# First version of a three-layer graph-attention, MLP and layernorm kernel in raw Bass, with a software pipeline over five engines and hand-counted semaphores

A Trainium2 kernel in raw Bass, reviewed for correctness before it was run.

## The reference

~~~python
import numpy as np
import jax
import jax.numpy as jnp
def _softmax(x, axis=-1):
    return jax.nn.softmax(x, axis=axis)
def _gelu(x):
    return jax.nn.gelu(x, approximate=True)
def _silu(x):
    return jax.nn.silu(x)
def _sigmoid(x):
    return jax.nn.sigmoid(x)
def _layernorm(x, axis=-1, eps=1e-05):
    m = jnp.mean(x, axis=axis, keepdims=True)
    v = jnp.var(x, axis=axis, keepdims=True)
    return (x - m) / jnp.sqrt(v + eps)
def _scatter_add(tgt, idx, src, axis=0):
    return tgt.at[idx].add(src)
def _segment_sum(src, seg, n):
    return jax.ops.segment_sum(src, seg, n)
kernel_name = 'mk_adj_resnorm_d1_adj_r2_7becdf'
def setup_inputs(seed: int=0):
    np.random.seed(seed)
    _w = jnp.asarray
    def _rec_inputs():
        import jax
        import jax.numpy as jnp
        _gk = jax.random.key(seed)
        x = -0.0002928 + 1 * jax.random.normal(jax.random.fold_in(_gk, 1), (64, 128, 256), jnp.float32)
        _a = jax.random.bernoulli(jax.random.fold_in(_gk, 2), 0.125, (64, 128, 128))
        _a = jnp.logical_or(_a, jnp.swapaxes(_a, -1, -2))
        _a = jnp.logical_or(_a, jnp.eye(128, dtype=bool))
        adj = _a.astype(jnp.int32)
        return (x, adj)
    x, adj = _rec_inputs()
    def _L0_gnn_setup():
        import jax, jax.numpy as jnp
        import numpy as np
        L = 3
        D = 256
        B, N = (8, 512)
        EPS = 1e-05
        def layernorm(x, gamma, beta):
            mu = jnp.mean(x, axis=-1, keepdims=True)
            var = jnp.var(x, axis=-1, keepdims=True)
            return (x - mu) * jax.lax.rsqrt(var + EPS) * gamma + beta
        key = jax.random.key(seed)
        ks = jax.random.split(key, 12)
        s = 1.0 / np.sqrt(D)
        node_features = jax.random.normal(ks[0], (B, N, D), dtype=jnp.float32)
        adjacency_matrix = jax.random.randint(ks[1], (B, N, N), 0, 2, dtype=jnp.int32)
        return {'node_features': node_features, 'adjacency_matrix': adjacency_matrix, 'attn_w': jax.random.normal(ks[2], (L, 2 * D), dtype=jnp.float32) * (1.0 / np.sqrt(2 * D)), 'attn_b': jax.random.normal(ks[3], (L,), dtype=jnp.float32) * 0.01, 'W1': jax.random.normal(ks[4], (L, D, 4 * D), dtype=jnp.float32) * s, 'b1': jnp.zeros((L, 4 * D), dtype=jnp.float32), 'W2': jax.random.normal(ks[5], (L, 4 * D, D), dtype=jnp.float32) * (1.0 / np.sqrt(4 * D)), 'b2': jnp.zeros((L, D), dtype=jnp.float32), 'g1': jnp.ones((L, D), dtype=jnp.float32), 'beta1': jnp.zeros((L, D), dtype=jnp.float32), 'g2': jnp.ones((L, D), dtype=jnp.float32), 'beta2': jnp.zeros((L, D), dtype=jnp.float32)}
    _L0_gnn_all = _L0_gnn_setup()
    _L0_gnn_in = {k: v for k, v in _L0_gnn_all.items() if k in ('attn_w', 'attn_b', 'W1', 'b1', 'W2', 'b2', 'g1', 'beta1', 'g2', 'beta2')}
    del _L0_gnn_all
    return {'x': x, 'adj': adj, 'L0_gnn_attn_w': _L0_gnn_in['attn_w'], 'L0_gnn_attn_b': _L0_gnn_in['attn_b'], 'L0_gnn_W1': _L0_gnn_in['W1'], 'L0_gnn_b1': _L0_gnn_in['b1'], 'L0_gnn_W2': _L0_gnn_in['W2'], 'L0_gnn_b2': _L0_gnn_in['b2'], 'L0_gnn_g1': _L0_gnn_in['g1'], 'L0_gnn_beta1': _L0_gnn_in['beta1'], 'L0_gnn_g2': _L0_gnn_in['g2'], 'L0_gnn_beta2': _L0_gnn_in['beta2']}
def reference(x, adj, L0_gnn_attn_w, L0_gnn_attn_b, L0_gnn_W1, L0_gnn_b1, L0_gnn_W2, L0_gnn_b2, L0_gnn_g1, L0_gnn_beta1, L0_gnn_g2, L0_gnn_beta2):
    import jax
    import jax.numpy as jnp
    def _L0_gnn_ref(node_features, adjacency_matrix, attn_w, attn_b, W1, b1, W2, b2, g1, beta1, g2, beta2):
        import jax, jax.numpy as jnp
        import numpy as np
        L = 3
        D = 256
        B, N = (8, 512)
        EPS = 1e-05
        def layernorm(x, gamma, beta):
            mu = jnp.mean(x, axis=-1, keepdims=True)
            var = jnp.var(x, axis=-1, keepdims=True)
            return (x - mu) * jax.lax.rsqrt(var + EPS) * gamma + beta
        n = adjacency_matrix.shape[-1]
        mask = adjacency_matrix.astype(jnp.float32) + jnp.eye(n, dtype=jnp.float32) > 0
        x = node_features
        d = x.shape[-1]
        for l in range(attn_w.shape[0]):
            si = x @ attn_w[l, :d]
            sj = x @ attn_w[l, d:]
            scores = si[:, :, None] + sj[:, None, :] + attn_b[l]
            scores = jnp.where(scores >= 0, scores, 0.2 * scores)
            scores = jnp.where(mask, scores, -jnp.inf)
            attn = jax.nn.softmax(scores, axis=-1)
            agg = jnp.einsum('bij,bjd->bid', attn, x)
            h = layernorm(x + agg, g1[l], beta1[l])
            ff = jax.nn.gelu(h @ W1[l] + b1[l], approximate=False) @ W2[l] + b2[l]
            x = layernorm(h + ff, g2[l], beta2[l])
        return x
    x = _layernorm(x + _L0_gnn_ref(x, adj, L0_gnn_attn_w, L0_gnn_attn_b, L0_gnn_W1, L0_gnn_b1, L0_gnn_W2, L0_gnn_b2, L0_gnn_g1, L0_gnn_beta1, L0_gnn_g2, L0_gnn_beta2), axis=-1)
    return x
_drawn_inputs = setup_inputs
def setup_inputs(seed=0):
    import zlib
    import numpy as np
    out = dict(_drawn_inputs(seed))
    spreads = {'L0_gnn_b1': (0.0, 0.1),
     'L0_gnn_b2': (0.0, 0.1),
     'L0_gnn_g1': (1.0, 0.2),
     'L0_gnn_beta1': (0.0, 0.1),
     'L0_gnn_g2': (1.0, 0.2),
     'L0_gnn_beta2': (0.0, 0.1)}
    factors = {'L0_gnn_attn_b': 64.0}
    for name, (base, spread) in spreads.items():
        noise = np.random.default_rng([zlib.crc32(name.encode()), seed]).standard_normal(out[name].shape)
        drawn = base * np.exp(spread * noise) if base else spread * noise
        out[name] = jnp.asarray(drawn.astype(out[name].dtype))
    for name, factor in factors.items():
        out[name] = (out[name] * factor).astype(out[name].dtype)
    return out
~~~

## The kernel

A first version; none has passed the check yet.

The kernel keeps all of x in SBUF and runs 48 units (three layers of 16 groups of four graphs) through a pipeline in which attention scores, neighbour mixing, the MLP and the two layernorms of neighbouring units overlap. Every matmul except the transposes runs in float32r. Activations, weights and probabilities are split into a rounded high part and a remainder, with three products summed, to stay close to fp32. Each engine runs the same `run_steps` skeleton, and dependences are expressed as semaphore counts that are linear in the unit number. The last layer also adds the original x, reloaded from DRAM, and applies the closing layernorm before the store.

~~~python
from contextlib import ExitStack
import concourse.bass as bass
from concourse import mybir
ALU = mybir.AluOpType
ACT = mybir.ActivationFunctionType
F32 = mybir.dt.float32
F32R = mybir.dt.float32r
I32 = mybir.dt.int32
AX_X = mybir.AxisListType.X
P = 128
EPS = 1e-5
MASKED = 1e30
SLOPE = 0.2
def gnn_layers_resnorm_kernel(nc, x, adj, attn_w, attn_b, W1, b1, W2, b2, g1, beta1, g2, beta2, out):
    B, N, D = x.shape
    L, _, F = W1.shape
    G = 4
    NG = B // G
    U = L * NG
    KD = D // P
    KF = F // P
    T = G * N
    GD = G * D
    assert N == P and T == 512 and NG == 16 and KD == 2 and KF == 8
    with ExitStack() as ctx:
        def sb(name, shape, dt=F32):
            return ctx.enter_context(nc.sbuf_tensor(name, shape, dt))
        def psum(name, shape):
            return ctx.enter_context(nc.psum_tensor(name, shape, F32))
        def sem(name):
            return ctx.enter_context(nc.semaphore(name))
        X = sb("X", [P, B * D])
        w1_raw = sb("w1_raw", [P, KD, F])
        w2_raw = sb("w2_raw", [P, KF, D])
        w1_hi = sb("w1_hi", [P, KD, F], F32R)
        w1_lo = sb("w1_lo", [P, KD, F], F32R)
        w2_hi = sb("w2_hi", [P, KF, D], F32R)
        w2_lo = sb("w2_lo", [P, KF, D], F32R)
        wi_rows = sb("wi_rows", [P, L, D])
        wj_rows = sb("wj_rows", [P, L, D])
        bias_attn = sb("bias_attn", [P, L])
        g1_rows = sb("g1_rows", [P, L, D])
        c1_rows = sb("c1_rows", [P, L, D])
        g2_rows = sb("g2_rows", [P, L, D])
        beta2_rows = sb("beta2_rows", [P, L, D])
        g1_cols = sb("g1_cols", [P, L, KD])
        beta1_cols = sb("beta1_cols", [P, L, KD])
        b1_cols = sb("b1_cols", [P, L, KF])
        ident = sb("ident", [P, P])
        neg_ident = sb("neg_ident", [P, P])
        neg_ident_r = sb("neg_ident_r", [P, P], F32R)
        minus_half = sb("minus_half", [P, G])
        adj_in = sb("adj_in", [P, T], I32)
        offset = sb("offset", [P, T])
        dot_junk = sb("dot_junk", [P, 2, D])
        si_raw = sb("si_raw", [P, G])
        neg_si = sb("neg_si", [P, G])
        sj = sb("sj", [P, G])
        sj_hi = sb("sj_hi", [P, G], F32R)
        sj_lo = sb("sj_lo", [P, G], F32R)
        neg_scores = sb("neg_scores", [P, T])
        neg_max = sb("neg_max", [P, G])
        prob = sb("prob", [P, T])
        row_sum = sb("row_sum", [P, G])
        row_inv = sb("row_inv", [P, G])
        pt_hi = sb("pt_hi", [P, T], F32R)
        pt_lo = sb("pt_lo", [P, T], F32R)
        x_hi = sb("x_hi", [P, GD], F32R)
        x_lo = sb("x_lo", [P, GD], F32R)
        res1 = sb("res1", [P, GD])
        stats1 = sb("stats1", [P, G, 6])
        moments1 = sb("moments1", [P, G, 2])
        scratch1 = sb("scratch1", [P, 4, G])
        z1 = sb("z1", [P, GD])
        q = sb("q", [P, GD])
        ht = sb("ht", [P, KD, T])
        ht_hi = sb("ht_hi", [P, KD, T], F32R)
        ht_lo = sb("ht_lo", [P, KD, T], F32R)
        act_out = sb("act_out", [P, 2, T])
        act_hi = sb("act_hi", [P, KF, T], F32R)
        act_lo = sb("act_lo", [P, KF, T], F32R)
        res2 = sb("res2", [P, GD])
        stats2 = sb("stats2", [P, G, 6])
        moments2 = sb("moments2", [P, G, 2])
        scratch2 = sb("scratch2", [P, 4, G])
        y = sb("y", [P, GD])
        stats3 = sb("stats3", [P, G, 6])
        moments3 = sb("moments3", [P, G, 2])
        scratch3 = sb("scratch3", [P, 4, G])
        ps_mix = psum("ps_mix", [P, 2, T])
        ps_mlp = psum("ps_mlp", [P, 2, T])
        ps_hid = [psum("ps_hid0", [P, T]), psum("ps_hid1", [P, T])]
        ps_scores = psum("ps_scores", [P, T])
        ps_pt = psum("ps_pt", [P, T])
        params_in = sem("params_in")
        x_in = sem("x_in")
        adj_landed = sem("adj_landed")
        w1_in = sem("w1_in")
        w2_in = sem("w2_in")
        x_first_in = sem("x_first_in")
        stored = sem("stored")
        norm_const = sem("norm_const")
        neg_ident_done = sem("neg_ident_done")
        ident_done = sem("ident_done")
        w1_split = sem("w1_split")
        w1_hi_done = sem("w1_hi_done")
        w2_split = sem("w2_split")
        w2_hi_done = sem("w2_hi_done")
        c1_done = sem("c1_done")
        dots_done = sem("dots_done")
        sj_hi_done = sem("sj_hi_done")
        sj_done = sem("sj_done")
        neg_si_done = sem("neg_si_done")
        blocked_done = sem("blocked_done")
        offset_done = sem("offset_done")
        scores_mm = sem("scores_mm")
        neg_scores_done = sem("neg_scores_done")
        leaky_done = sem("leaky_done")
        neg_max_done = sem("neg_max_done")
        prob_done = sem("prob_done")
        row_inv_done = sem("row_inv_done")
        pt_mm = sem("pt_mm")
        pt_hi_done = sem("pt_hi_done")
        pt_done = sem("pt_done")
        x_hi_done = sem("x_hi_done")
        x_lo_done = sem("x_lo_done")
        mix_mm = sem("mix_mm")
        res1_done = sem("res1_done")
        stats1_done = sem("stats1_done")
        moments1_done = sem("moments1_done")
        norm1_step = sem("norm1_step")
        z1_done = sem("z1_done")
        q_step = sem("q_step")
        zt_mm = sem("zt_mm")
        ht_done = sem("ht_done")
        ht_hi_done = sem("ht_hi_done")
        ht_lo_done = sem("ht_lo_done")
        hid_mm = sem("hid_mm")
        gelu_done = sem("gelu_done")
        act_hi_done = sem("act_hi_done")
        act_lo_done = sem("act_lo_done")
        mlp_mm = sem("mlp_mm")
        res2_done = sem("res2_done")
        stats2_done = sem("stats2_done")
        moments2_done = sem("moments2_done")
        norm2_step = sem("norm2_step")
        z2_done = sem("z2_done")
        x_scaled = sem("x_scaled")
        x_done = sem("x_done")
        res3_done = sem("res3_done")
        stats3_done = sem("stats3_done")
        moments3_done = sem("moments3_done")
        norm3_step = sem("norm3_step")
        y_done = sem("y_done")
        LAST = (L - 1) * NG
        N_PARAMS = 8 + 2 * KD + L
        def group(u):
            return u % NG
        def layer(u):
            return u // NG
        def xg(u):
            return X[:, bass.ds(group(u) * GD, GD)]
        def xb(u, b):
            return X[:, bass.ds(group(u) * GD + b * D, D)]
        def row(params, u):
            return params[:, bass.ds(layer(u), 1), :].rearrange("p o d -> p (o d)")
        def rows4(params, u):
            return params[:, bass.ds(layer(u), 1), :].broadcast_to([P, G, D])
        def col(params, u, c):
            return params[:, bass.ds(layer(u), 1), c]
        def by_graph(ap):
            return ap.rearrange("p (b d) -> p b d", b=G)
        def need(eng, semaphore, value):
            if not isinstance(value, int) or value > 0:
                eng.wait_ge(semaphore, value)
        def run_steps(eng, start, step, swap_weights=None, enter_layer=None):
            start()
            step(0, close=None)
            with eng.Fori(0, L - 1) as l:
                if enter_layer is not None:
                    enter_layer(l + 1)
                with eng.Fori(1, NG) as g:
                    step(l * NG + g, close="x")
                if swap_weights is not None:
                    swap_weights(l + 1)
                step(l * NG + NG, close="x")
            with eng.Fori(LAST + 1, U - 3) as t:
                step(t, close="y")
            step(U - 3, close="y", dots=False)
            step(U - 2, close="y", dots=False, scores=False)
            step(U - 1, close="y", dots=False, scores=False, mix=False)
            step(U, close="y", dots=False, scores=False, mix=False, mlp=False)
        ctx.enter_context(nc.allow_non_contiguous_dma(reason="3072 small parameters go down the partitions, once"))
        block = ctx.enter_context(nc.Block())
        @block.sync
        def _(sp):
            def param(dst, src):
                sp.dma_start(dst, src).then_inc(params_in, 16)
            def rows_of(src):
                return src.rearrange("(o l) d -> o l d", o=1).broadcast_to([P, L, src.shape[1]])
            def load_x(g):
                sp.dma_start(by_graph(X[:, bass.ds(g * GD, GD)]),
                             x[bass.ds(g * G, G), :, :].rearrange("b i d -> i b d")).then_inc(x_in, 16)
            def load_adj(u):
                need(sp, blocked_done, u)
                sp.dma_start(by_graph(adj_in[:, :]),
                             adj[bass.ds(group(u) * G, G), :, :].rearrange("b i j -> i b j")
                             ).then_inc(adj_landed, 16)
                sp.wait_ge(adj_landed, 16 * u + 16)
            def load_weights(l):
                need(sp, w1_split, l)
                sp.dma_start(w1_raw[:, :, :], W1[bass.ds(l, 1), :, :].rearrange("o (k p) f -> p (o k) f", p=P)
                             ).then_inc(w1_in, 16)
                need(sp, w2_split, l)
                sp.dma_start(w2_raw[:, :, :], W2[bass.ds(l, 1), :, :].rearrange("o (k p) d -> p (o k) d", p=P)
                             ).then_inc(w2_in, 16)
            def start():
                load_x(0)
                param(wi_rows[:, :, :], rows_of(attn_w[:, 0:D]))
                param(wj_rows[:, :, :], rows_of(attn_w[:, D:2 * D]))
                param(bias_attn[:, :], attn_b.rearrange("(o l) -> o l", o=1).broadcast_to([P, L]))
                load_adj(0)
                for k in range(KD):
                    param(g1_cols[:, :, k], g1[:, k * P:(k + 1) * P].rearrange("l p -> p l"))
                    param(beta1_cols[:, :, k], beta1[:, k * P:(k + 1) * P].rearrange("l p -> p l"))
                param(g1_rows[:, :, :], rows_of(g1))
                param(c1_rows[:, :, :], rows_of(beta1))
                param(y[:, 0:L * D].rearrange("p (l d) -> p l d", l=L), rows_of(b2))
                param(g2_rows[:, :, :], rows_of(g2))
                param(beta2_rows[:, :, :], rows_of(beta2))
                for l in range(L):
                    param(b1_cols[:, l, :], b1[l, :].rearrange("(k p) -> p k", p=P))
                load_weights(0)
                sp.wait_ge(x_in, 16)
                load_x(1)
                load_adj(1)
                sp.wait_ge(x_in, 32)
                with sp.Fori(2, NG) as g:
                    load_x(g)
                    sp.wait_ge(x_in, 16 * g + 16)
            def step(t, close, dots=True, scores=True, mix=True, mlp=True):
                if close == "y":
                    n = t - 1 - LAST
                    need(sp, stored, 16 * n)
                    sp.dma_start(by_graph(y[:, :]),
                                 x[bass.ds(group(t - 1) * G, G), :, :].rearrange("b i d -> i b d")
                                 ).then_inc(x_first_in, 16)
                if scores:
                    load_adj(t + 2)
                if close == "y":
                    sp.wait_ge(y_done, G * n + G)
                    sp.dma_start(out[bass.ds(group(t - 1) * G, G), :, :].rearrange("b i d -> i b d"),
                                 by_graph(y[:, :])).then_inc(stored, 16)
            run_steps(sp, start, step, enter_layer=load_weights)
            sp.wait_ge(stored, 16 * NG)
        @block.gpsimd
        def _(pool):
            def offsets(u):
                pool.wait_ge(blocked_done, u + 1)
                pool.wait_ge(neg_si_done, u + 1)
                for b in range(G):
                    pool.tensor_scalar(offset[:, b * N:(b + 1) * N], offset[:, b * N:(b + 1) * N], MASKED,
                                       neg_si[:, b:b + 1], ALU.mult, ALU.add).then_inc(offset_done, 1)
            def normalise(n, first, moments_done, moments, scratch, norm_step, src, dst, dst_done):
                var, rstd, nmean, shift = (scratch[:, i, :] for i in range(4))
                pool.wait_ge(moments_done, G * n + G + first)
                need(pool, dst_done, G * n + first)
                pool.tensor_scalar(var, moments[:, :, 1], EPS, None, ALU.add).then_inc(norm_step, 1)
                pool.tensor_scalar(nmean, moments[:, :, 0], -1.0, None, ALU.mult).then_inc(norm_step, 1)
                pool.wait_ge(norm_step, 4 * n + 2 + first)
                pool.tensor_tensor(rstd, var, minus_half[:, :], ALU.pow).then_inc(norm_step, 1)
                pool.wait_ge(norm_step, 4 * n + 3 + first)
                pool.tensor_tensor(shift, nmean, rstd, ALU.mult).then_inc(norm_step, 1)
                pool.wait_ge(norm_step, 4 * n + 4 + first)
                for b in range(G):
                    pool.tensor_scalar(dst[:, b * D:(b + 1) * D], src[:, b * D:(b + 1) * D], rstd[:, b:b + 1],
                                       shift[:, b:b + 1], ALU.mult, ALU.add).then_inc(dst_done, 1)
            def normalise1(u):
                need(pool, zt_mm, KD * u)
                need(pool, q_step, 2 * u)
                normalise(u, 0, moments1_done, moments1, scratch1, norm1_step, res1, z1, z1_done)
            def residual1(u):
                pool.wait_ge(z1_done, G * u + G)
                pool.wait_ge(c1_done, 1)
                need(pool, res2_done, 2 * u)
                pool.tensor_tensor(by_graph(q[:, :]), by_graph(z1[:, :]), rows4(g1_rows, u), ALU.mult
                                   ).then_inc(q_step, 1)
                pool.wait_ge(q_step, 2 * u + 1)
                pool.tensor_tensor(by_graph(q[:, :]), by_graph(q[:, :]), rows4(c1_rows, u), ALU.add
                                   ).then_inc(q_step, 1)
            def normalise2(u):
                pool.wait_ge(x_done, u + 1)
                normalise(u, 1, moments2_done, moments2, scratch2, norm2_step, res2, res2, z2_done)
            def update_x(u):
                pool.wait_ge(z2_done, G * u + G + 1)
                pool.tensor_tensor(by_graph(xg(u)), by_graph(res2[:, :]), rows4(g2_rows, u), ALU.mult
                                   ).then_inc(x_scaled, 1)
                pool.wait_ge(x_scaled, u + 2)
                pool.tensor_tensor(by_graph(xg(u)), by_graph(xg(u)), rows4(beta2_rows, u), ALU.add
                                   ).then_inc(x_done, 1)
            def start():
                for tile in (ident, neg_ident):
                    pool.memset(tile[:, :], 0.0).then_inc(ident_done, 1)
                pool.memset(minus_half[:, :], -0.5).then_inc(norm_const, 1)
                for i, free in enumerate((z2_done, x_scaled, x_done)):
                    pool.memset(res2[:, i:i + 1], 0.0).then_inc(free, 1)
                pool.memset(scratch2[:, 0, 0:1], 0.0).then_inc(norm2_step, 1)
                pool.wait_ge(ident_done, 2)
                for tile, fill in ((ident, 1.0), (neg_ident, -1.0)):
                    pool.affine_select(out=tile[:, :], in_=tile[:, :], compare_op=ALU.not_equal, fill=fill, base=0,
                                       pattern=[[-1, P]], channel_multiplier=1).then_inc(ident_done, 1)
                pool.wait_ge(params_in, 16 * N_PARAMS)
                pool.tensor_tensor(c1_rows[:, :, :], c1_rows[:, :, :], y[:, 0:L * D].rearrange("p (l d) -> p l d", l=L), ALU.add
                                   ).then_inc(c1_done, 1)
                pool.wait_ge(norm_const, 1)
                offsets(0)
                normalise1(0)
                offsets(1)
            def step(t, close, dots=True, scores=True, mix=True, mlp=True):
                if mlp:
                    residual1(t)
                if close:
                    normalise2(t - 1)
                if mix:
                    normalise1(t + 1)
                if scores:
                    offsets(t + 2)
                if close:
                    update_x(t - 1)
                if close == "y":
                    n = t - 1 - LAST
                    normalise(n, 0, moments3_done, moments3, scratch3, norm3_step, y, y, y_done)
            run_steps(pool, start, step)
        @block.scalar
        def _(act):
            def split_weights(l):
                act.wait_ge(w1_in, 16 * l + 16)
                need(act, hid_mm, l * (NG * KF))
                act.activation(w1_hi[:, :, :], w1_raw[:, :, :], ACT.Copy).then_inc(w1_hi_done, 1)
                act.wait_ge(w2_in, 16 * l + 16)
                need(act, mlp_mm, l * (NG * 2))
                act.activation(w2_hi[:, :, :], w2_raw[:, :, :], ACT.Copy).then_inc(w2_hi_done, 1)
            def x_high(u):
                need(act, mix_mm, 2 * u)
                need(act, x_lo_done, u)
                act.activation(x_hi[:, :], xg(u), ACT.Copy).then_inc(x_hi_done, 1)
            def softmax_numerators(u):
                act.wait_ge(neg_max_done, u + 1)
                need(act, pt_mm, u)
                need(act, row_inv_done, u)
                for b in range(G):
                    act.activation(prob[:, b * N:(b + 1) * N], neg_scores[:, b * N:(b + 1) * N], ACT.Exp,
                                   bias=neg_max[:, b:b + 1], scale=-1.0, accum_out=row_sum[:, b:b + 1]
                                   ).then_inc(prob_done, 1)
            def pt_high(u):
                act.wait_ge(pt_mm, u + 1)
                need(act, mix_mm, 2 * u)
                need(act, pt_done, u)
                act.activation(pt_hi[:, :], ps_pt[:, :], ACT.Copy).then_inc(pt_hi_done, 1)
            def h_transposed(u):
                for k in range(KD):
                    act.wait_ge(zt_mm, KD * u + k + 1)
                    if k == 0:
                        need(act, ht_lo_done, u)
                        need(act, hid_mm, KF * u)
                    for dst, done in ((ht, ht_done), (ht_hi, ht_hi_done)):
                        act.activation(dst[:, k, :], ps_mix[:, k, :], ACT.Identity, bias=col(beta1_cols, u, k),
                                       scale=col(g1_cols, u, k)).then_inc(done, 1)
            def gelu(u, c):
                act.wait_ge(hid_mm, KF * u + c + 1)
                need(act, act_lo_done, KF * u + c - 1)
                act.activation(act_out[:, c % 2, :], ps_hid[c % 2][:, :], ACT.Gelu, bias=col(b1_cols, u, c)
                               ).then_inc(gelu_done, 1)
                act.wait_ge(gelu_done, KF * u + c + 1)
                if c == 0:
                    need(act, mlp_mm, 2 * u)
                act.activation(act_hi[:, c, :], act_out[:, c % 2, :], ACT.Copy).then_inc(act_hi_done, 1)
            def start():
                act.wait_ge(x_in, 16)
                x_high(0)
                act.wait_ge(params_in, 16 * N_PARAMS)
                softmax_numerators(0)
                pt_high(0)
                split_weights(0)
                h_transposed(0)
                act.wait_ge(x_in, 32)
                x_high(1)
                softmax_numerators(1)
                pt_high(1)
            def step(t, close, dots=True, scores=True, mix=True, mlp=True):
                if mlp:
                    for c in range(KF):
                        gelu(t, c)
                if scores:
                    x_high(t + 2)
                    softmax_numerators(t + 2)
                if mix:
                    h_transposed(t + 1)
                if scores:
                    pt_high(t + 2)
            run_steps(act, start, step, swap_weights=split_weights)
        @block.vector
        def _(dve):
            def split_weights(l):
                dve.wait_ge(w1_hi_done, l + 1)
                need(dve, hid_mm, l * (NG * KF))
                dve.tensor_tensor(w1_lo[:, :, :], w1_raw[:, :, :], w1_hi[:, :, :].bitcast(F32), ALU.subtract
                                  ).then_inc(w1_split, 1)
                dve.wait_ge(w2_hi_done, l + 1)
                need(dve, mlp_mm, l * (NG * 2))
                dve.tensor_tensor(w2_lo[:, :, :], w2_raw[:, :, :], w2_hi[:, :, :].bitcast(F32), ALU.subtract
                                  ).then_inc(w2_split, 1)
            def token_dots(u):
                dve.wait_ge(x_in, 16 * group(u) + 16)
                need(dve, neg_si_done, u)
                need(dve, sj_done, u)
                for n in range(2 * G):
                    b = n % G
                    sign, weights, dot = (-1.0, wi_rows, si_raw) if n < G else (1.0, wj_rows, sj)
                    need(dve, dots_done, 2 * G * u + n - 1)
                    dve.scalar_tensor_tensor(dot_junk[:, n % 2, :], xb(u, b), sign, row(weights, u), ALU.mult,
                                             ALU.mult, accum_out=dot[:, b:b + 1]).then_inc(dots_done, 1)
                dve.wait_ge(dots_done, 2 * G * u + G)
                need(dve, offset_done, G * u)
                dve.tensor_scalar(neg_si[:, :], si_raw[:, :], bias_attn[:, bass.ds(layer(u), 1)], None, ALU.subtract
                                  ).then_inc(neg_si_done, 1)
                dve.wait_ge(dots_done, 2 * G * u + 2 * G)
                need(dve, scores_mm, u)
                dve.tensor_copy(sj_hi[:, :], sj[:, :]).then_inc(sj_hi_done, 1)
                dve.wait_ge(sj_hi_done, u + 1)
                dve.tensor_tensor(sj_lo[:, :], sj[:, :], sj_hi[:, :].bitcast(F32), ALU.subtract).then_inc(sj_done, 1)
            def compare(u):
                dve.wait_ge(adj_landed, 16 * u + 16)
                need(dve, neg_scores_done, u)
                dve.tensor_tensor(by_graph(offset[:, :]), by_graph(adj_in[:, :]),
                                  neg_ident[:, :].unsqueeze(1).broadcast_to([P, G, N]), ALU.is_le
                                  ).then_inc(blocked_done, 1)
            def masked_scores(u):
                dve.wait_ge(scores_mm, u + 1)
                dve.wait_ge(offset_done, G * u + G)
                need(dve, prob_done, G * u)
                dve.tensor_tensor(neg_scores[:, :], ps_scores[:, :], offset[:, :], ALU.add).then_inc(neg_scores_done, 1)
                dve.wait_ge(neg_scores_done, u + 1)
                dve.scalar_tensor_tensor(neg_scores[:, :], neg_scores[:, :], SLOPE, neg_scores[:, :], ALU.mult, ALU.min
                                         ).then_inc(leaky_done, 1)
                dve.wait_ge(leaky_done, u + 1)
                dve.tensor_reduce(neg_max[:, :], by_graph(neg_scores[:, :]), AX_X, ALU.min).then_inc(neg_max_done, 1)
            def invert_sums(u):
                dve.wait_ge(prob_done, G * u + G)
                need(dve, res1_done, G * u)
                dve.reciprocal(row_inv[:, :], row_sum[:, :]).then_inc(row_inv_done, 1)
            def x_low(u):
                dve.wait_ge(x_hi_done, u + 1)
                need(dve, mix_mm, 2 * u)
                dve.tensor_tensor(x_lo[:, :], xg(u), x_hi[:, :].bitcast(F32), ALU.subtract).then_inc(x_lo_done, 1)
            def pt_low(u):
                dve.wait_ge(pt_hi_done, u + 1)
                need(dve, mix_mm, 2 * u)
                dve.tensor_tensor(pt_lo[:, :], ps_pt[:, :], pt_hi[:, :].bitcast(F32), ALU.subtract).then_inc(pt_done, 1)
            def add_mix(u):
                dve.wait_ge(row_inv_done, u + 1)
                need(dve, z1_done, G * u)
                for b in range(G):
                    if b % 2 == 0:
                        dve.wait_ge(mix_mm, 2 * u + b // 2 + 1)
                    dve.scalar_tensor_tensor(res1[:, b * D:(b + 1) * D], ps_mix[:, b // 2, (b % 2) * D:(b % 2 + 1) * D],
                                             row_inv[:, b:b + 1], xb(u, b), ALU.mult, ALU.add).then_inc(res1_done, 1)
            def statistics(n, first, src, src_done, per_src, stats, stats_done, moments, moments_done, norm_step):
                need(dve, moments_done, G * n + first)
                for b in range(G):
                    if b % (G // per_src) == 0:
                        dve.wait_ge(src_done, per_src * n + b // (G // per_src) + 1)
                    dve.bn_stats(stats[:, b, :], src[:, b * D:(b + 1) * D]).then_inc(stats_done, 1)
                need(dve, norm_step, 4 * n + first)
                for b in range(G):
                    dve.wait_ge(stats_done, G * n + b + 1)
                    dve.bn_aggr(moments[:, b, :], stats[:, b, :]).then_inc(moments_done, 1)
            def statistics1(u):
                statistics(u, 0, res1, res1_done, G, stats1, stats1_done, moments1, moments1_done, norm1_step)
            def h_low(u):
                dve.wait_ge(ht_hi_done, KD * u + KD)
                dve.wait_ge(ht_done, KD * u + KD)
                need(dve, hid_mm, KF * u)
                dve.tensor_tensor(ht_lo[:, :, :], ht[:, :, :], ht_hi[:, :, :].bitcast(F32), ALU.subtract
                                  ).then_inc(ht_lo_done, 1)
            def act_low(u, c):
                dve.wait_ge(act_hi_done, KF * u + c + 1)
                if c == 0:
                    need(dve, mlp_mm, 2 * u)
                dve.tensor_tensor(act_lo[:, c, :], act_out[:, c % 2, :], act_hi[:, c, :].bitcast(F32), ALU.subtract
                                  ).then_inc(act_lo_done, 1)
            def add_mlp(u):
                dve.wait_ge(q_step, 2 * u + 2)
                dve.wait_ge(z2_done, G * u + 1)
                dve.wait_ge(x_scaled, u + 1)
                for i in range(2):
                    dve.wait_ge(mlp_mm, 2 * u + i + 1)
                    dve.tensor_tensor(res2[:, i * T:(i + 1) * T], ps_mlp[:, i, :], q[:, i * T:(i + 1) * T], ALU.add
                                      ).then_inc(res2_done, 1)
            def add_input(u):
                n = u - LAST
                dve.wait_ge(x_done, u + 2)
                dve.wait_ge(x_first_in, 16 * n + 16)
                dve.tensor_tensor(y[:, :], xg(u), y[:, :], ALU.add).then_inc(res3_done, 1)
                statistics(n, 0, y, res3_done, 1, stats3, stats3_done, moments3, moments3_done, norm3_step)
            def scores_to_mix(u):
                masked_scores(u)
                x_low(u)
                invert_sums(u)
                pt_low(u)
            def start():
                dve.memset(moments2[:, :, :], 0.0).then_inc(moments2_done, 1)
                dve.wait_ge(ident_done, 4)
                dve.tensor_copy(neg_ident_r[:, :], neg_ident[:, :]).then_inc(neg_ident_done, 1)
                dve.wait_ge(params_in, 16 * N_PARAMS)
                token_dots(0)
                compare(0)
                scores_to_mix(0)
                split_weights(0)
                add_mix(0)
                statistics1(0)
                h_low(0)
                token_dots(1)
                compare(1)
                scores_to_mix(1)
                token_dots(2)
            def step(t, close, dots=True, scores=True, mix=True, mlp=True):
                def low(c):
                    if mlp:
                        act_low(t, c)
                if close:
                    add_mlp(t - 1)
                low(0)
                if close:
                    statistics(t - 1, 1, res2, res2_done, 2, stats2, stats2_done, moments2, moments2_done, norm2_step)
                low(1)
                low(2)
                if mix:
                    add_mix(t + 1)
                low(3)
                if mix:
                    statistics1(t + 1)
                low(4)
                if scores:
                    compare(t + 2)
                low(5)
                low(6)
                low(7)
                if scores:
                    masked_scores(t + 2)
                    x_low(t + 2)
                if close == "y":
                    add_input(t - 1)
                if mix:
                    h_low(t + 1)
                if scores:
                    invert_sums(t + 2)
                if dots:
                    token_dots(t + 3)
                if scores:
                    pt_low(t + 2)
            run_steps(dve, start, step, swap_weights=split_weights)
        @block.tensor
        def _(pe):
            def split_product(dst, products, done=None):
                last = None
                for n, (stationary, moving) in enumerate(products):
                    last = pe.matmul(dst, stationary, moving, start=(n == 0), stop=(n == len(products) - 1))
                if done is not None:
                    last.then_inc(done, 1)
            def spread_scores(u):
                pe.wait_ge(sj_done, u + 1)
                need(pe, neg_scores_done, u)
                for b in range(G):
                    split_product(ps_scores[:, b * N:(b + 1) * N],
                                  [(half[:, b:b + 1].broadcast_to([P, N]), neg_ident_r[:, :]) for half in (sj_hi, sj_lo)],
                                  scores_mm if b == G - 1 else None)
            def transpose_probs(u):
                pe.wait_ge(prob_done, G * u + G)
                need(pe, pt_done, u)
                for b in range(G):
                    last = pe.transpose(ps_pt[:, b * N:(b + 1) * N], prob[:, b * N:(b + 1) * N], ident[:, :])
                last.then_inc(pt_mm, 1)
            def mix_neighbours(u):
                pe.wait_ge(pt_done, u + 1)
                pe.wait_ge(x_lo_done, u + 1)
                need(pe, ht_hi_done, KD * u)
                need(pe, ht_done, KD * u)
                for b in range(G):
                    tok, feat = slice(b * N, (b + 1) * N), slice(b * D, (b + 1) * D)
                    split_product(ps_mix[:, b // 2, (b % 2) * D:(b % 2 + 1) * D],
                                  [(pt_hi[:, tok], x_hi[:, feat]), (pt_hi[:, tok], x_lo[:, feat]),
                                   (pt_lo[:, tok], x_hi[:, feat])],
                                  mix_mm if b % 2 else None)
            def transpose_z(u):
                pe.wait_ge(z1_done, G * u + G)
                pe.wait_ge(res1_done, G * u + G)
                for k in range(KD):
                    for b in range(G):
                        last = pe.transpose(ps_mix[:, k, b * N:(b + 1) * N], z1[:, b * D + k * P:b * D + (k + 1) * P],
                                            ident[:, :])
                    last.then_inc(zt_mm, 1)
            def first_product(u, c):
                if c == 0:
                    pe.wait_ge(ht_lo_done, u + 1)
                    pe.wait_ge(w1_split, layer(u) + 1)
                need(pe, gelu_done, KF * u + c - 1)
                cols = slice(c * P, (c + 1) * P)
                split_product(ps_hid[c % 2][:, :],
                              [(w[:, k, cols], h[:, k, :]) for w, h in ((w1_hi, ht_hi), (w1_lo, ht_hi), (w1_hi, ht_lo))
                               for k in range(KD)], hid_mm)
            def second_product(u, b):
                tok = slice(b * N, (b + 1) * N)
                dst = ps_mlp[:, b // 2, (b % 2) * D:(b % 2 + 1) * D]
                if b == 0:
                    pe.wait_ge(w2_split, layer(u) + 1)
                    need(pe, res2_done, 2 * u)
                for c in range(KF):
                    if b == 0:
                        pe.wait_ge(act_hi_done, KF * u + c + 1)
                    pe.matmul(dst, act_hi[:, c, tok], w2_hi[:, c, :], start=(c == 0), stop=False)
                    pe.matmul(dst, act_hi[:, c, tok], w2_lo[:, c, :], start=False, stop=False)
                for c in range(KF):
                    if b == 0:
                        pe.wait_ge(act_lo_done, KF * u + c + 1)
                    last = pe.matmul(dst, act_lo[:, c, tok], w2_hi[:, c, :], start=False, stop=(c == KF - 1))
                if b % 2:
                    last.then_inc(mlp_mm, 1)
            def start():
                pe.wait_ge(ident_done, 4)
                pe.wait_ge(neg_ident_done, 1)
                spread_scores(0)
                transpose_probs(0)
                mix_neighbours(0)
                transpose_z(0)
                spread_scores(1)
                transpose_probs(1)
            def step(t, close, dots=True, scores=True, mix=True, mlp=True):
                if mlp:
                    first_product(t, 0)
                    first_product(t, 1)
                if mix:
                    mix_neighbours(t + 1)
                if mlp:
                    for c in range(2, KF):
                        first_product(t, c)
                if scores:
                    spread_scores(t + 2)
                if mlp:
                    second_product(t, 0)
                if mix:
                    transpose_z(t + 1)
                if mlp:
                    second_product(t, 1)
                    second_product(t, 2)
                if scores:
                    transpose_probs(t + 2)
                if mlp:
                    second_product(t, 3)
            run_steps(pe, start, step)
_INS = ['x', 'adj', 'L0_gnn_attn_w', 'L0_gnn_attn_b', 'L0_gnn_W1', 'L0_gnn_b1', 'L0_gnn_W2', 'L0_gnn_b2',
        'L0_gnn_g1', 'L0_gnn_beta1', 'L0_gnn_g2', 'L0_gnn_beta2']
_OUTS = [((64, 128, 256), 'float32')]
def kernel(**inputs):
    import numpy as _np
    import concourse.bacc as _bacc
    from concourse import mybir as _mybir
    from concourse.bass_utils import run_bass_kernel_spmd as _run
    nc = _bacc.Bacc("TRN2", target_bir_lowering=False, num_devices=1, dynamic_dma_scratch_size=1024)
    arrays, args = {}, []
    for name in _INS:
        a = _np.ascontiguousarray(inputs[name])
        arrays[f"in_{name}_dram"] = a
        args.append(nc.dram_tensor(f"in_{name}_dram", a.shape, _mybir.dt.from_np(a.dtype), kind="ExternalInput").ap())
    for i, (shape, dtype) in enumerate(_OUTS):
        dt = _mybir.dt.from_np(_np.dtype(dtype))
        args.append(nc.dram_tensor(f"out_{i}_dram", shape, dt, kind="ExternalOutput").ap())
    gnn_layers_resnorm_kernel(nc, *args)
    r = _run(nc, [arrays], core_ids=[0])
    got = tuple(r.results[0][f"out_{i}_dram"] for i in range(len(_OUTS)))
    return got[0]
~~~

## The check

The check is the build for the chip, then a run in the instruction-level simulator with its race detector on. The run must end, and the outputs must be finite and agree with the reference within bounds. The ways it can end:

A. it passes
B. a data race: two accesses to the same memory (SBUF, PSUM or DRAM) that nothing orders, a PSUM bank conflict among them
C. a semaphore race: a wait that different increments can meet, or an increment or clear that is not ordered with a wait and can change what the wait sees
D. deadlock or hang: instructions wait on each other for ever, whether the build finds the cycle, the simulator stops, or the run times out
E. NaN or inf turns up in an output or on the way
F. wrong values: finite, but they differ from the reference by more than the check allows
G. a read of memory that was never written or still holds another tile's data, or an access out of bounds
H. the build refuses the kernel: no space, an operand or instruction that the hardware rules do not allow, or a check of the builder such as low-precision accumulation
I. the chip stops the program with an error

## The review, before the run

**Space.** The large tensors sum to 226,816 bytes per partition, of which X is 65,536 and `act_hi`/`act_lo` are 32,768. The small ones add about 1,056 bytes at 32-byte padding, giving 227,872. The Trainium skill's SBUF page gives 224 KiB active minus the descriptor scratch. With `dynamic_dma_scratch_size=1024`, if that counts bytes per partition, 228,352 remain. Only a few hundred bytes are spare, so it fits, but coarser padding would break it. PSUM is exactly 8 banks (2+2+1+1+1+1).

**Loop coverage.** Steps run 0, 1..32, 33..44, then 45..48. Dots reach unit 47 at t=44, scores at 45, mix at 46, and the MLP at 47. The y closes give n=0..15, so `stored` ends at 256 = `16 * NG`. `N_PARAMS` = 8+4+3 = 15 matches the 15 `param` calls.

**PSUM banks.**
- `ps_mix` is rewritten by `transpose_z` only after `res1_done` reaches 4u+4, and by the next mix only after both `ht_done` and `ht_hi_done` reach 2u.
- DVE reads bank 0 after the first `mix_mm` while PE fills bank 1.
- `ps_hid` alternates, and `gelu_done >= KF*u+c-1` frees the bank used by c-2.
- `ps_pt` is read by ACT, then by DVE after `pt_hi_done`; PE returns after `pt_done`.
- Accumulation groups sharing a bank run one after another. By the skill's PSUM page, a later `start` clears bits but not finished data.

**Reused SBUF.**
- `offset`: `compare` waits for `neg_scores_done >= u`.
- `neg_si`: rewritten after `offset_done >= G*u`.
- `z1`: waits for `zt_mm` and `q_step`.
- `res2`: waits for `z2_done >= G*u+1` and `x_scaled >= u+1`.
- `act_out`: waits for `act_lo_done`.
- `dot_junk`: waits for two-back completion.
- `x_hi`, `pt_hi` and their low parts: wait for `mix_mm >= 2*u`.
- In the first two layers X of unit u is rewritten at step u+1 and next read at step u+13. `add_mlp` has by then carried the Pool clock to DVE.

**The starting tokens.** `z2_done`, `x_scaled`, `x_done`, `norm2_step` and `moments2_done` each start at 1, and the `first=1` offsets match. The memset of `res2[:, 2:3]` signals only `x_done`, which `add_mlp(0)` does not wait for. `q_step >= 2` comes from a later Pool instruction, so in-order completion covers it. The counted waits on `dots_done` and `stats_done` rest on the same property.

**DMA semaphores.** `x_in`, `adj_landed`, `w1_in`, `w2_in`, `x_first_in` and `stored` never have two transfers in flight. `params_in` is only awaited at its total. This satisfies the skill's DMA page on shared semaphores.

**Deadlock.** In step t, `token_dots(t+3)` needs `offsets(t+2)`, whose `compare(t+2)` precedes it on DVE. `add_input(t-1)` needs `update_x(t-1)`, which follows `offsets(t+2)`; that is already enabled. `split_weights(1)` waits for `mlp_mm >= 32`. PE reaches this at the end of step 15, because ACT has already issued `softmax_numerators(17)`. SP's `load_weights(2)` needs `w1_split >= 2`, produced before DVE step 16; adjacency 18 is already loaded. No cycle was found. Zero-valued register waits at n=0 are trivially met.

**Numerics.** `is_le` against `neg_ident` never blocks the diagonal. `min(0.2v, v)` on negated scores is the leaky ReLU. Blocked entries become 2e29 and exp gives 0. `row_inv` is finite because `neg_max` is the row's own minimum of `neg_scores`, so one term of each row sum is exp(0) = 1. `c1_rows` holds beta1 + b2, so `q` is h + b2. Transposed tiles pair with per-partition `g1_cols`/`beta1_cols`. The three-product split leaves only the lo·lo term out.

**Initialisation.** No buffer is read before it is written. `y` holds b2 until `c1_done` and is fully reloaded before `add_input`.

**Least trusted.** The narrow SBUF margin comes first, together with register-offset bias and scale operands such as `col(g1_cols, u, k)`, which rest on builder support. Next is `accum_out` on `scalar_tensor_tensor`, assumed to sum.

Chances: A 0.62, B 0.09, C 0.03, D 0.05, E 0.01, F 0.07, G 0.01, H 0.11, I 0.01.

Forecast: A

## The result

The version passed the check.

## Why

The pass fits the code read place by place. No earlier try and no run with a part left out is shown, so the links below come from reading, and every slip named is not run.

**PSUM.** `ps_mix` is used twice per unit, first for the mix and then for transposed z1. `transpose_z` has `pe.wait_ge(res1_done, G * u + G)`, so DVE has finished reading all four graphs. The next mix has both `need(pe, ht_hi_done, KD * u)` and `need(pe, ht_done, KD * u)`, because ACT reads each bank twice. With only `ht_done`, the later `ht_hi` read would be ordered through `pt_done` instead: `h_low(u-1)` waits for `ht_hi_done >= KD*u` and precedes `pt_low(u)` on DVE, so this wait repeats an indirect path.

**Hidden units.** `ps_hid[c % 2]` is reused after `need(pe, gelu_done, KF * u + c - 1)`. That count means the GELU of c-2 has ended. One less would free the bank too early.

**The residual buffer.** `res2` is written by DVE, normalised in place by Pool, and read by `update_x`. `add_mlp(u)` waits for `z2_done >= G*u+1` and `x_scaled >= u+1`. Each semaphore starts with one token, so these counts mean that unit u-1 is finished. Without the tokens, `add_mlp(0)` would wait for a `z2_done` that only a later `normalise2(0)` raises, and that needs statistics of `add_mlp(0)`'s output: a deadlock.

**X across layers.** `update_x(u)` runs in step u+1, and `token_dots(u+16)` reads in step u+13. `normalise2` waits on `x_done`, and `add_mlp` waits on `z2_done`, so DVE is behind the rewrite by then.

**X on ACT.** `x_high` itself has no wait on `x_in` after the two in `start`. For unit 2 the path runs through the GELUs of step 0. `gelu(0, 2)` waits for `act_lo_done >= 1`, `act_low(0, 0)` follows `token_dots(2)` on DVE, and that waits for `x_in >= 48`. From unit 3 on, `need(act, mix_mm, 2 * u)` gives a second path, since the mix of u-1 waits for a `pt_low` that follows `token_dots(u)`. Moving `x_high` above the GELU loop would leave unit 2's load unordered with ACT's read.

**y.** It holds b2 until `c1_done`, and SP first overwrites it in step 33 with no wait on `c1_done`. Before that, `load_adj(34)` waits for `blocked_done >= 34`. The DVE `compare(33)` behind it runs in step 31, after an `add_mlp` that waited on `q_step`, and Pool raises that only after `c1_done`. Later rounds are ordered by `stored`, `x_first_in` and `y_done`.

**No cycle.** In step t DVE reaches `token_dots(t+3)` after `compare(t+2)`, and Pool's `offsets(t+2)` needs that compare and the dots of the step before. `split_weights(1)` comes before step 16 and needs `mlp_mm >= 32`; everything PE needs for that is issued in step 15 or earlier on every engine.

**Numerics.** `ALU.is_le` against `neg_ident` cannot block a diagonal entry, so each row sum includes an unmasked term. Blocked entries are about 2e29 after the slope, and the exponential returns zero. The three-product splits drop the low-by-low product.

**Space.** By the review's count only a few hundred bytes per partition are spare. The build accepting it shows that the layout fits; it does not show the margin.

The evidence does not settle how far the numbers are from the bounds, nor which of several redundant paths the detector relied on.

## On a chip

A simulator pass leaves open whether the chip finishes each engine's instructions in the order the code relies on, for example when the third `res2` memset is covered only by a later Pool increment. It also leaves open the accuracy of the chip's `ACT.Gelu`, `ACT.Exp` and `ALU.pow`. This rests on the code; nothing shown ran on a chip.

## The review in hindsight

The forecast was right. What decided it was working through the reuse waits per buffer and the pipeline order with numbers, above all the starting tokens and `split_weights(1)` at step 15. The space verdict also held: the review counted 227,872 bytes against 228,352 and still gave H only 0.11.

Two closings were thinner than they looked. "`add_mlp` has by then carried the Pool clock to DVE" covers DVE alone, while ACT also reads X in `x_high`, and for units from 2 on that function names no `x_in` wait. The ordering exists, through `act_lo_done` for unit 2 and also `mix_mm` later, but the review did not trace it.

The other is y: "holds b2 until `c1_done` and is fully reloaded before `add_input`" settles initialisation. It does not settle what keeps SP's reload behind Pool's read of b2; that is the `blocked_done` chain. Neither gap changed the result.

## What to carry to other kernels

In a hand-synchronised pipeline, list every engine that reads a shared buffer and find a path to each one, since a path to one reader does not by itself cover the others. Where a reader has no direct wait, trace the indirect path at the first trips separately from the steady state, because the prologue may order its instructions differently. When a bank or buffer has two readers, check that the next writer is ordered after both, directly or through a path that can be named.
